# A change to a kernel

A Trainium2 kernel in raw Bass. Each change is traced through the code before it is run; then its result is given, and at the end why.

## The inputs

The reference program's inputs, by name, type and shape:

~~~text
x: float32 [3125, 256]
src: int32 [50000]
dst: int32 [50000]
edge_attr_2: float32 [50000, 2]
L0_gnn_W1: float32 [256, 128]
L0_gnn_b1: float32 [128]
L0_gnn_W2: float32 [128, 256]
L0_gnn_b2: float32 [256]
L1_gnn_W_forward: float32 [64, 256]
L1_gnn_W_reverse: float32 [64, 256]
L1_gnn_attn_forward: float32 [1, 4, 64]
L2_gnn_W0: float32 [256, 256]
L2_gnn_al0: float32 [4, 64]
L2_gnn_ar0: float32 [4, 64]
L2_gnn_W1: float32 [256, 256]
L2_gnn_al1: float32 [4, 64]
L2_gnn_ar1: float32 [4, 64]
L2_gnn_W2: float32 [256, 256]
L2_gnn_al2: float32 [4, 64]
L2_gnn_ar2: float32 [4, 64]
L3_gnn_W: float32 [256, 256]
L3_gnn_att_src: float32 [4, 64]
L3_gnn_att_dst: float32 [4, 64]
L3_gnn_bias: float32 [256]
~~~

## The kernel

This version passes the check below. Parts that the changes do not touch are left out, as marked.

~~~python
from contextlib import ExitStack
import concourse.bass as bass
from concourse import mybir
from concourse.alu_op_type import AluOpType as ALU
ACT = mybir.ActivationFunctionType
AX = mybir.AxisListType
F32 = mybir.dt.float32
F16 = mybir.dt.float16
BF16 = mybir.dt.bfloat16
I32 = mybir.dt.int32
U32 = mybir.dt.uint32
RMAX = bass.bass_isa.ReduceOp.max
P = 128
N = 3125
E = 50000
NB = -(-N // P)
NP = NB * P
T = 392
GT = 14
G = T // GT
SLOTS = 4
RING = GT // 2
TC = T // 4
# ... lines 24 to 27 left out
H = 4
D = 64
DW = D + 1
# ... lines 31 to 34 left out
    def __init__(self, sem, n=0):
        self.sem, self.n = sem, n
    def add(self, ins, by=1):
# ... lines 38 to 45 left out
class Scope:
    def __init__(self, nc, ctx, tag):
        self.nc, self.ctx, self.tag, self.sems = nc, ctx, tag, []
        ctx.callback(self.release)
    def release(self):
        nums = sorted(x.num for x in self.sems)
        while nums:
            k = 1
            while k < len(nums) and nums[k] == nums[0] + k:
                k += 1
            self.nc.gpsimd.sem_clear(range(nums[0], nums[0] + k))
            nums = nums[k:]
        for x in self.sems:
            self.nc.release_semaphore(x)
    def sb(self, name, shape, dt):
        return self.ctx.enter_context(self.nc.sbuf_tensor(f"{self.tag}_{name}", shape, dt))
    def ps(self, name, shape, dt=F32):
        return self.ctx.enter_context(self.nc.psum_tensor(f"{self.tag}_{name}", shape, dt))
    def sem(self, name):
        self.sems.append(self.nc.alloc_semaphore(f"{self.tag}_{name}"))
        return self.sems[-1]
    def pool_dma_sem(self, name):
        return self.nc.alloc_semaphore(f"{self.tag}_{name}")
def flat(ap):
    return ap.rearrange("p a f -> p (a f)")
def spread(ap, n, width):
    return ap.rearrange("p (n o) -> p n o", o=1).to_broadcast([P, n, width])
def rows_of(ap):
    return ap.rearrange("(b p) f -> p b f", p=P)
LG = 16
NLG = 26
TILES = LG * NLG
class Records:
    def __init__(self, nc, ctx):
        self.dram = nc.dram_tensor("records", (P * TILES, 4), F32).ap()
        self.rec = ctx.enter_context(nc.sbuf_tensor("rec", [P, T, 4], F32))
        self.place = ctx.enter_context(nc.sbuf_tensor("place", [P, T], U32))
        self.tile_block = ctx.enter_context(nc.sbuf_tensor("tile_block", [P, TILES], I32))
# ... lines 84 to 91 left out
def load_nodes(nc, x, x_in, w, w_in, ident):
    with ExitStack() as ctx:
        s = Scope(nc, ctx, "load")
        zeroed, x_loaded, ident_set = s.sem("zeroed"), s.sem("x_loaded"), s.sem("ident_set")
        block = ctx.enter_context(nc.Block())
        @block.vector
        def _(dve):
            dve.memset(x[:, NB - 1, :], 0.0).then_inc(zeroed, 1)
        @block.sync
        def _(sync):
            full = (NB - 1) * P
            sync.dma_start(x[:, 0:NB - 1, :], rows_of(x_in[0:full, :])).then_inc(x_loaded, 16)
            sync.wait_ge(zeroed, 1)
            sync.dma_start(x[0:N - full, NB - 1, :], x_in[full:N, :]).then_inc(x_loaded, 16)
            sync.dma_start(w[:], w_in.rearrange("(k p) n -> p k n", p=P)).then_inc(x_loaded, 16)
            sync.wait_ge(x_loaded, 48)
        @block.gpsimd
        def _(pool):
            pool.memset(ident[:], 0.0).then_inc(ident_set, 1)
            pool.wait_ge(ident_set, 1)
            pool.affine_select(out=ident[:], in_=ident[:], compare_op=ALU.not_equal, fill=1.0, base=0,
                               pattern=[[-1, P]], channel_multiplier=1).then_inc(ident_set, 1)
            pool.wait_ge(ident_set, 2)
NG = 5
BG = NB // NG
def normalise(nc, tag, x, h, records=None):
    with ExitStack() as ctx:
# ... lines 119 to 127 left out
        block = ctx.enter_context(nc.Block())
# ... lines 129 to 131 left out
        def _(pool):
            if records is not None:
                scatter_records(pool, records, 12)
        @block.vector
        def _(dve):
            dve.memset(eps[:], 1e-5).then_inc(eps_set, 1)
            for g in range(NG + 1):
                if g < NG:
                    for b in range(g * BG, (g + 1) * BG):
                        dve.bn_stats(stats[:, b, :], x[:, b, :]).then_inc(stats_ready, 1)
                    dve.wait_ge(stats_ready, (g + 1) * BG)
                    for b in range(g * BG, (g + 1) * BG):
                        dve.bn_aggr(mv[:, b, :], stats[:, b, :]).then_inc(mv_ready, 1)
                if g >= 1:
                    at = group(g - 1)
                    dve.wait_ge(sd_ready, g)
                    dve.reciprocal(rstd[:, at], sd[:, at]).then_inc(rstd_ready, 1)
                    dve.wait_ge(rstd_ready, g)
                    dve.scalar_tensor_tensor(shift[:, at], mv[:, at, 0], -1.0, rstd[:, at], ALU.mult, ALU.mult).then_inc(shift_ready, 1)
        @block.scalar
        def _(act):
            act.wait_ge(eps_set, 1)
            for g in range(NG + 1):
                if g < NG:
                    act.wait_ge(mv_ready, (g + 1) * BG)
                    act.activation(sd[:, group(g)], mv[:, group(g), 1], ACT.Sqrt, bias=eps[:, 0:1]).then_inc(sd_ready, 1)
                if g >= 1:
                    act.wait_ge(shift_ready, g)
                    for b in range((g - 1) * BG, g * BG):
                        act.activation(h[:, b, :], x[:, b, :], ACT.Relu, bias=shift[:, b:b + 1],
# ... lines 162 to 170 stand in the diff
        raw = s.sb("raw", [P, kk * P], F32) if stacked else None
        vectors = s.sb("vectors", [P, 2, H * D], F32) if full > width else None
        products = s.sb("products", [P, 2, kk, H * D], F32) if full > width else None
        turned = s.sb("turned", [P, UN, kk * P], F32)
        bias_all = s.sb("bias_all", [P, 1, 256], F32) if biased else None
        bias_in, bias_added = s.sem("bias_in"), s.sem("bias_added")
        ps_t = s.ps("ps_t", [P, UN, 512])
        ps_o = s.ps("ps_o", [P, UN, 512])
        w_in, w_ready, w_turned, w_multiplied = s.sem("w_in"), s.sem("w_ready"), s.sem("w_turned"), s.sem("w_multiplied")
        turn_ready, turn_copied, made, taken = (s.sem(n) for n in (
            "turn_ready", "turn_copied", "made", "taken"))
        block = ctx.enter_context(nc.Block())
        @block.sync
        def _(sync):
            if biased:
                sync.dma_start(bias_all[:, 0, :], biased[1].rearrange("(a n) -> a n", a=1).to_broadcast([P, 256])).then_inc(bias_in, 16)
            if stacked:
                sync.dma_start(raw[0:64, :], stacked[0]).then_inc(w_in, 16)
                sync.dma_start(raw[64:P, :], stacked[1]).then_inc(w_in, 16)
# ... lines 190 to 198 stand in the diff
                pool.wait_ge(bias_in, 16)
                for g in range(NG):
                    rows = biased[0][:, g * BG:(g + 1) * BG, :]
                    pool.tensor_tensor(rows, rows, bias_all[:].to_broadcast([P, BG, 256]), ALU.add).then_inc(bias_added, 1)
                pool.wait_ge(bias_added, NG)
            if records is not None:
                scatter_records(pool, records, 4 if biased else 16)
        @block.tensor
        def _(pe):
            if stacked:
                pe.wait_ge(w_in, 48)
                for k in range(kk):
                    last = pe.transpose(ps_o[:, 0, k * P:(k + 1) * P], raw[:, k * P:(k + 1) * P], ident[:])
                last.then_inc(w_turned, 1)
            for n in range(NB + 2):
                if n < NB:
                    if n >= UN:
                        pe.wait_ge(turn_copied, n - UN + 1)
                    for k in range(kk):
                        last = pe.transpose(ps_t[:, n % UN, k * P:(k + 1) * P], h[:, n, k * P:(k + 1) * P], ident[:])
                    last.then_inc(turn_ready, 1)
# ... lines 220 to 234 stand in the diff
                    last.then_inc(made, 1)
        @block.scalar
        def _(act):
            for n in range(NB):
                act.wait_ge(turn_ready, n + 1)
                if n >= UN:
                    act.wait_ge(made, n - UN + 1)
                act.copy(turned[:, n % UN, :], ps_t[:, n % UN, 0:kk * P]).then_inc(turn_copied, 1)
        @block.vector
        def _(dve):
            if stacked:
                dve.wait_ge(w_turned, 1)
                dve.tensor_copy(w[:, :, 0:width], ps_o[:, 0, 0:kk * P].rearrange("p (k n) -> p k n", k=kk)).then_inc(w_ready, 1)
                dve.wait_ge(w_ready, 1)
                by_head = [P, kk, H, D]
                for k in range(2):
                    dve.tensor_tensor(products[:, k].rearrange("p c (h d) -> p c h d", h=H),
# ... lines 252 to 262 stand in the diff
                    dve.tensor_reduce(w[:, :, width + k * H:width + (k + 1) * H], products[:, k].rearrange("p c (h d) -> p c h d", h=H),
# ... lines 264 to 278 stand in the diff
        zeros_set = s.sem("zeros_set")
        block = ctx.enter_context(nc.Block())
        @block.vector
        def _(dve):
            dve.memset(zeros[:].bitcast(U32), 0).then_inc(zeros_set, 1)
        @block.scalar
        def _(act):
            act.wait_ge(zeros_set, 1)
            for q in range(ZD):
                act.dma_start(table.rearrange("(q p w) -> q p w", q=ZD, p=P)[q], zeros[:, 0:ZW]).then_inc(table_zero, 16)
def adjacency(nc, src, dst, attr, table, table_zero, zeros, room, key_rows, ident, dinv, records):
    with ExitStack() as ctx:
        s = Scope(nc, ctx, "adj")
        src_i = s.sb("src_i", [P, T], I32)
# ... lines 293 to 296 left out
        spare = s.sb("spare", [P, T], F32)
        after = s.sb("after", [P, P], BF16)
        pair = s.sb("pair", [P, 4], BF16)
        rows = s.sb("rows", [P, SLOTS, GT * P], F32)
        same = s.sb("same", [P, RING * (GT + 2), P], BF16)
        own = s.sb("own", [P, 2, RING, P], BF16)
# ... lines 303 to 312 left out
        nothing = s.sb("nothing", [P, P], BF16)
# ... lines 314 to 317 left out
        ps_t = s.ps("ps_t", [P, 4, P])
        ps_deg = s.ps("ps_deg", [P, 512])
        ps = s.ps("ps", [P, SLOTS, 512])
        at = s.sb("at", [P, T, 2], F32)
# ... lines 322 to 332 left out
        before = s.sb("before", [P, NB], F32)
# ... lines 334 to 339 left out
        attr_in, empty_set, empty_out, step_s, held_ready, held_summed, ends_ready, ends_turned, beyond_ready, beyond_summed, ranked = (
# ... lines 341 to 352 left out
        block = ctx.enter_context(nc.Block())
        @block.sync
        def _(sync):
            sync.dma_start(src_i[:], src).then_inc(edges_in, 16)
            sync.dma_start(dst_i[:], dst).then_inc(edges_in, 16)
            sync.dma_start(at[:], attr.rearrange("p (t c) -> p t c", c=2)).then_inc(attr_in, 16)
# ... lines 359 to 364 left out
            with sync.Fori(0, CELL_TURNS) as i:
                for u in range(SLOTS):
                    sync.wait_ge(row_free, i * SLOTS + u + 1)
                    sync.sem_inc(sp_pass, 1)
                    sync.dma_start(rows[:, u, :], key_rows[bass.ds((i * SLOTS + u) * GT, GT), :]
                                   .rearrange("(a t) p -> a (t p)", a=1).to_broadcast([P, GT * P])).then_inc(row_in[u], 16)
# ... lines 371 to 405 left out
        def _(pe):
# ... lines 407 to 409 left out
            for c in range(4):
                last = pe.transpose(ps_t[0:TC, c, :], key[:, c * TC:(c + 1) * TC], ident[:])
            last.then_inc(keys_turned, 1)
# ... lines 413 to 415 left out
            def rank_sums():
# ... lines 417 to 420 left out
                pe.transpose(ps_r[0:NB, 0, 0:P], records.ends[:], ident[:]).then_inc(ends_turned, 1)
# ... lines 422 to 424 left out
            def turn(i):
                for u in range(SLOTS):
# ... lines 427 to 429 left out
                    for half in range(2):
                        for r in range(RING):
# ... lines 432 to 434 left out
                            for k in range(j, GT):
                                last = pe.matmul(ps[:, u, 2 * k:2 * k + 2], same[:, r * GT + k, :], equal,
                                                 start=(j == 0 and k == 0), stop=False, skip_group_check=True)
                            if r < RING - 1:
                                last.then_inc(same_used, 1)
                        last.then_inc(same_used, 1)
# ... lines 441 to 446 left out
                    last.then_inc(counted, 1)
# ... lines 448 to 610 left out
TURN = CS * CBLK
# ... lines 612 to 617 left out
        ps = s.ps("ps", [P, TURN, 512])
# ... lines 619 to 622 left out
        block = ctx.enter_context(nc.Block())
        tab = table.rearrange("(b p) d -> p b d", p=P)
        @block.gpsimd
        def _(pool):
            scatter_records(pool, records, 88)
        @block.sync
        def _(sync):
            with sync.Fori(0, TURNS) as i:
                for u in range(CS):
                    sync.wait_ge(chunk_free, i * CS + u + 1)
                    sync.sem_inc(sp_pass, 1)
                    sync.dma_start(cols[:, u], tab[:, :, bass.ds((i * CS + u) * CW, CW)]).then_inc(chunk_in[u], 16)
            sync.wait_ge(chunk_free, TURNS * CS + 1)
            sync.dma_start(cols[:, 0, :, 0:P], tab[:, :, TURNS * TURN * P:NB * P]).then_inc(chunk_in[0], 16)
# ... lines 637 to 658 left out
        def _(dve):
            dve.sem_inc(bank_free, TURN)
            step = Count(dve_step)
            with dve.Fori(0, TURNS) as i:
                step.enter(i, TURN * per)
                for bank in range(TURN):
                    dve.wait_ge(summed, i * TURN + bank + 1)
                    emit(dve, bass.ds(i * TURN + bank, 1), ps[:, bank, :], step, tensors)
                    dve.sem_inc(bank_free, 1)
                step.leave(TURNS)
            dve.wait_ge(summed, NB)
            emit(dve, slice(NB - 1, NB), ps[:, 0, :], step, tensors)
# ... lines 671 to 673 left out
        rest = s.sb("rest", [P, NB, width], F32)
        step, hi_done, mid_done = s.sem("step"), s.sem("hi_done"), s.sem("mid_done")
        block = ctx.enter_context(nc.Block())
        groups = [slice(g * BG, (g + 1) * BG) for g in range(NG)]
        @block.gpsimd
        def _(pool):
            scatter_records(pool, records, 8)
        @block.vector
        def _(dve):
            for b in groups:
                dve.tensor_tensor(scaled[:, b, :], feats[:, b, :], spread(dinv[:, b], BG, width), ALU.mult).then_inc(step, 1)
            for g, b in enumerate(groups):
                dve.wait_ge(hi_done, g + 1)
                dve.tensor_tensor(rest[:, b, :], scaled[:, b, :], parts[:, b, 0:width], ALU.subtract).then_inc(step, 1)
            for g, b in enumerate(groups):
                dve.wait_ge(mid_done, g + 1)
                dve.tensor_tensor(parts[:, b, 2 * width:], rest[:, b, :], parts[:, b, width:2 * width], ALU.subtract).then_inc(step, 1)
            dve.wait_ge(step, 3 * NG)
        @block.scalar
        def _(act):
            for g, b in enumerate(groups):
                act.wait_ge(step, g + 1)
                act.copy(parts[:, b, 0:width], scaled[:, b, :]).then_inc(hi_done, 1)
            for g, b in enumerate(groups):
                act.wait_ge(step, NG + g + 1)
                act.copy(parts[:, b, width:2 * width], rest[:, b, :]).then_inc(mid_done, 1)
# ... lines 700 to 702 left out
        scaled = s.sb("scaled", [P, NB, width], F32)
        parts = s.sb("parts", [P, NB, 3 * width], BF16)
        next_parts = s.sb("next_parts", [P, NB, 3 * width], BF16)
        bias_all = s.sb("bias_all", [P, width], F32)
        bias_in = s.sem("bias_in")
# ... lines 708 to 710 left out
            def _(sync):
                sync.dma_start(bias_all[:], bias.rearrange("(a n) -> a n", a=1).to_broadcast([P, width])).then_inc(bias_in, 16)
                sync.wait_ge(bias_in, 16)
# ... lines 714 to 742 left out
BANKS = 6
# ... lines 744 to 751 left out
        block = ctx.enter_context(nc.Block())
        @block.sync
        def _(sync):
            sync.dma_start(rows_of(node_rows), rows[:]).then_inc(written, 16)
            sync.wait_ge(written, 16)
        @block.gpsimd
        def _(pool):
            scatter_records(pool, records, 4)
def edge_layer(nc, records, node_rows, ident, x):
    with ExitStack() as ctx:
# ... lines 762 to 792 left out
        ps = s.ps("ps", [P, BANKS, 512])
# ... lines 794 to 799 left out
        block = ctx.enter_context(nc.Block())
        @block.sync
        def _(sync):
            sync.wait_ge(records.scattered, T * 16)
            sync.dma_start(rec[:], records.dram.rearrange("(p j) c -> p j c", p=P)).then_inc(rec_in, 16)
        @block.gpsimd
        def _(pool):
            pool.iota(number_i[:], pattern=[[1, P]], base=0, channel_multiplier=0).then_inc(number_set, 1)
            scatter_records(pool, records, T)
            pool.wait_ge(rec_in, 16)
            for g in range(NLG):
                u = g % ROWS_RING
                if g >= ROWS_RING:
                    pool.wait_ge(row_free, g - ROWS_RING + 1)
                for k in range(LG):
                    j = g * LG + k
                    pool.indirect_dma_start(out=row[:, u, k, :], out_offset=None, in_=node_rows,
                                            in_offset=bass.IndirectOffsetOnAxis(rec[:, j, 0:1].bitcast(U32), 0),
                                            bounds_check=NP - 1).then_inc(gathered[u], 16)
# ... lines 819 to 885 left out
        def _(dve):
# ... lines 887 to 892 left out
            def own():
# ... lines 894 to 901 left out
            dve.tensor_scalar(away_from[:], rec[:, :, 1], -1.0, None, ALU.mult).then_inc(hot_const, 1)
# ... lines 903 to 922 left out
            def scores(g):
# ... lines 924 to 932 left out
                if g >= 1:
                    dve.wait_ge(turned, g)
                dve.tensor_reduce(top[:], score[:, v].rearrange("p k h -> p h k"), AX.X, ALU.max).then_inc(top_ready, 1)
            def best_so_far(g):
                dve.wait_ge(turned, g + 1)
                link(dve.tensor_reduce(new[:, g % 2:g % 2 + 1], ps_m[0:H, 0, 0:P], AX.X, ALU.max))
                link(dve.tensor_tensor(best[:, g + 1:g + 2], new[:, g % 2:g % 2 + 1], best[:, g:g + 1], ALU.max))
                dve.tensor_scalar(diag[:, g % 2, :], ident[0:H, 0:H], best[:, g + 1:g + 2], None, ALU.mult).then_inc(diag_ready, 1)
            def relative(g):
# ... lines 942 to 946 left out
                dve.tensor_tensor(low[:, v], score[:, v], m_all[:, g:g + 1, :].to_broadcast([P, LG, H]), ALU.subtract).then_inc(low_ready, 1)
                if g >= 1:
                    dve.tensor_tensor(fall[:, g, :], m_all[:, g - 1, :], m_all[:, g, :], ALU.subtract).then_inc(grow_ready, 1)
            def products(g):
# ... lines 951 to 953 left out
                items = [P, 2, H, D]
                for k in (slice(k, k + 2) for k in range(0, LG, 2)):
                    dve.tensor_tensor(heads[:, k, :, 0:D], msg[:, v, k, :].rearrange("p k (o d) -> p k o d", o=1).to_broadcast(items),
                                      heads[:, k, :, D:DW].to_broadcast(items), ALU.mult).then_inc(value_ready, 1)
            def blocks_of(g):
                _, at = nc.values_load_multi_w_load_instructions(records.tile_block[0:1, g * LG:(g + 1) * LG],
                                                                 engines=(mybir.EngineType.DVE,), min_val=0, max_val=NB - 1)
                return at
            def add(g, k, at):
# ... lines 963 to 970 left out
                dve.tensor_tensor(place, place, ps[:, j % BANKS, 0:MW], ALU.add).then_inc(bank_free, 1)
                dve.wait_ge(bank_free, j + 1)
            for g in range(NLG):
                at = blocks_of(g - 1) if g >= 1 else None
# ... lines 975 to 989 left out
            at = blocks_of(NLG - 1)
# ... lines 991 to 1015 left out
            for g in range(NG):
                b = slice(BG * g, BG * (g + 1))
                do(dve.tensor_tensor(x[:, b, :].rearrange("p b (h d) -> p b h d", h=H), x[:, b, :].rearrange("p b (h d) -> p b h d", h=H),
                                     heads[:, b, :, 0:D], ALU.add))
            own()
def attention_messages(nc, a, x, h, ident, records):
    node_rows = nc.dram_tensor("node_rows", (NP, F1), F32).ap()
    normalise(nc, "n1", x, h, records)
    with ExitStack() as ctx:
        rows = ctx.enter_context(nc.sbuf_tensor("l1_rows", [P, NB, F1], F32))
        project(nc, "pl", h, 2, None, 2 * D, rows, ident, (a["L1_gnn_W_forward"], a["L1_gnn_W_reverse"]),
                shared=a["L1_gnn_attn_forward"], records=records)
        source_rows(nc, rows, node_rows, records)
    edge_layer(nc, records, node_rows, ident, x)
HW = 3 * DW
WIDTHS = [4] * 4 + [3] * 3
WIDE = 4
CHUNKS = len(WIDTHS)
FIRST = [sum(WIDTHS[:i]) for i in range(CHUNKS + 1)]
GB = max(WIDTHS)
GC = GB * P
ITEMS = CHUNKS * H
SIZES = [4] * 4 + [3] * 3
UB = max(SIZES)
NU = len(SIZES)
UNITS = [(sum(SIZES[:q]), SIZES[q]) for q in range(NU)]
MASKS = 4
GROUPS = [(0, 8), (8, 16), (16, NB)]
LAST_UNIT = [1, 3, 6]
REACH = 80.0
TINY = 1e-37
# ... lines 1047 to 1055 stand in the diff
        cen = s.sb("cen", [P, NB, H], F32)
        z = s.sb("z", [P, NB, H], F32)
# ... lines 1058 to 1091 stand in the diff
            def do(ins):
                step.add(ins)
# ... lines 1094 to 1106 stand in the diff
            link(dve.scalar_tensor_tensor(mid[:], ext_all[:, 0:4], -REACH, mid[:], ALU.add, ALU.max))
            mid_all = mid[:].rearrange("p (o h) -> p o h", o=1).to_broadcast([P, NB, H])
            do(dve.tensor_tensor(cen[:], el, mid_all, ALU.subtract))
            assert step.n == CEN
            link(dve.tensor_tensor(z[:], er, mid_all, ALU.add))
            link(dve.tensor_scalar(z2[:], z[:], 0.2, None, ALU.mult))
            link(dve.tensor_tensor(top[:], z[:], z2[:], ALU.max))
            do(dve.tensor_tensor(z[:], z[:], top[:], ALU.subtract))
# ... lines 1115 to 1161 stand in the diff
                if 1 <= n <= 10:
                    rest_of(n - 1)
# ... lines 1164 to 1181 stand in the diff
        self.er = s.sb("er", [P, 2, GC], F32)
        self.col_in = [s.sem(f"col_in{g}") for g in range(len(GROUPS))]
        self.er_in = [s.sem(f"er_in{k}") for k in range(2)]
        self.tab = table.rearrange("(b p) d -> p b d", p=P)
        self.er_v = er_rows.rearrange("(b h) p -> h b p", h=H)
    def load_cols(self, sync, g, i):
        lo, hi = GROUPS[g]
        sync.dma_start(self.cols[:, lo:hi, 0:WIDTHS[i] * P], self.tab[:, lo:hi, FIRST[i] * P:FIRST[i + 1] * P]).then_inc(self.col_in[g], 16)
    def load_er(self, sync, n):
        i, k = divmod(n, H)
        sync.dma_start(self.er[:, n % 2, 0:WIDTHS[i] * P].rearrange("p (b q) -> p b q", b=WIDTHS[i]),
                       self.er_v[k:k + 1, FIRST[i]:FIRST[i + 1], :].to_broadcast([P, WIDTHS[i], P])).then_inc(self.er_in[n % 2], 16)
def attend(nc, tag, columns, t, parts, h, ident, residual, loops=None, last_x=None):
    with ExitStack() as ctx:
        s = Scope(nc, ctx, tag)
        cols, er, col_in, er_in = columns.cols, columns.er, columns.col_in, columns.er_in
        side = s.sb("side", [P, MASKS, UB, GC], F16)
        pos = s.sb("pos", [P, MASKS, UB, GC], F16)
        taken = s.sb("taken", [P, 2, GB, 2 * HW], F32)
        total = s.sb("total", [P, GB, DW], F32)
        bound = s.sb("bound", [P, GB], F32)
        rden = s.sb("rden", [P, GB], F32)
        eye = s.sb("eye", [P, P], F16) if loops is not None else None
        ps = s.ps("ps", [P, 2 * GB, 512])
        side_ready, pos_ready, masks_ready, masks_free, evacuated, taken_free, looped, finished, step_s, pe_pass = (
            s.sem(n) for n in ("side_ready", "pos_ready", "masks_ready", "masks_free", "evacuated", "taken_free", "looped",
                               "finished", "step", "pe_pass"))
        block = ctx.enter_context(nc.Block())
        @block.sync
        def _(sync):
            for n in range(ITEMS):
                i, k = divmod(n, H)
                if k == H - 1 and i + 1 < CHUNKS:
                    for g, (lo, hi) in enumerate(GROUPS):
                        sync.wait_ge(masks_ready, n * NU + LAST_UNIT[g] + 1)
                        columns.load_cols(sync, g, i + 1)
                if n + 2 < ITEMS:
                    sync.wait_ge(side_ready, (n + 1) * NU)
                    columns.load_er(sync, n + 2)
        @block.tensor
        def _(pe):
            pe.sem_inc(masks_free, MASKS)
            def item(n, k, nblk):
                pe.wait_ge(evacuated, n + 1)
                pe.sem_inc(pe_pass, 1)
                for q, (b0, nb) in enumerate(UNITS):
# ... lines 1228 to 1230 left out
                    for b in range(b0, b0 + nb):
                        for j in range(nblk):
# ... lines 1233 to 1235 left out
                            last = pe.matmul(bank[:, HW:2 * HW], side[:, slot, b - b0, j * P:(j + 1) * P], parts[:, b, 1, k, :],
                                             start=False, stop=(b == NB - 1), skip_group_check=True)
                    last.then_inc(masks_free, 1)
# ... lines 1239 to 1245 left out
        def _(act):
            def evacuate(n):
# ... lines 1248 to 1250 left out
                act.copy(taken[:, n % 2, 0:nblk, :], ps[:, GB * (n % 2):GB * (n % 2) + nblk, 0:2 * HW]).then_inc(evacuated, 1)
            act.sem_inc(evacuated, 2)
            for n in range(ITEMS):
                k, width = n % H, WIDTHS[n // H] * P
                act.wait_ge(er_in[n % 2], (n // 2 + 1) * 16)
                for q, (b0, nb) in enumerate(UNITS):
                    slot = (n * NU + q) % MASKS
                    act.wait_ge(masks_free, n * NU + q + 1)
                    for b in range(b0, b0 + nb):
                        last = act.activation(side[:, slot, b - b0, 0:width], er[:, n % 2, 0:width], ACT.Sigmoid,
                                              bias=t["elb"][:, b, k:k + 1], scale=STEEP)
                    last.then_inc(side_ready, 1)
# ... lines 1263 to 1266 left out
        def _(dve):
            step = Count(step_s)
            own = Count(looped)
# ... lines 1270 to 1283 left out
            def scale(n):
                rows, at, k, nblk = places(n)
                dve.wait_ge(step.sem, step.n)
                step.add(dve.tensor_tensor(third(n, 0), third(n, 0), spread(t["vs"][:, k, rows, :].rearrange("p b s -> p (b s)"), 2 * nblk, DW), ALU.mult))
            def both(n):
                rows, at, k, nblk = places(n)
# ... lines 1290 to 1292 left out
            def invert(n):
                rows, at, k, nblk = places(n)
# ... lines 1295 to 1298 left out
            def divide(n):
                rows, at, k, nblk = places(n)
# ... lines 1301 to 1304 left out
            def add(n):
                rows, at, k, nblk = places(n)
# ... lines 1307 to 1311 left out
            def positive(n, q):
# ... lines 1313 to 1315 left out
                if k == 0:
# ... lines 1317 to 1319 left out
                    if loops is not None:
# ... lines 1321 to 1323 left out
                        dve.wait_ge(own.sem, own.n)
                dve.wait_ge(side_ready, n * NU + q + 1)
                dve.tensor_tensor(pos[:, slot, 0:nb, 0:width], cols[:, b0:b0 + nb, 0:width], side[:, slot, 0:nb, 0:width], ALU.mult).then_inc(pos_ready, 1)
            def negative(n, q):
# ... lines 1328 to 1330 left out
                dve.tensor_tensor(side[:, slot, 0:nb, 0:width], cols[:, b0:b0 + nb, 0:width], pos[:, slot, 0:nb, 0:width],
                                  ALU.subtract).then_inc(masks_ready, 1)
            dve.sem_inc(taken_free, 2)
            if loops is not None:
                own.add(dve.tensor_copy(eye[:], ident[:]))
                dve.wait_ge(own.sem, own.n)
# ... lines 1337 to 1347 left out
            for part in (both, invert, divide, add):
                part(ITEMS - 2)
            for part in (add_middle, add_low, scale, both, invert, divide, add):
                part(ITEMS - 1)
            dve.wait_ge(step.sem, step.n)
            if loops is None:
                if last_x is not None:
                    dve.scalar_tensor_tensor(last_x[:], h[:], 0.0, last_x[:], ALU.max, ALU.add).then_inc(finished, 1)
                else:
                    dve.tensor_scalar(h[:], h[:], 0.0, None, ALU.max).then_inc(finished, 1)
                dve.wait_ge(finished, 1)
def gat_layer(nc, tag, table, er_rows, h, ident, weights, att_src, att_dst, residual, x=None, bias=None, last_x=None):
    with ExitStack() as ctx:
        s = Scope(nc, ctx, tag)
        t = {k: s.sb(k, [P, NB, H], F32) for k in ("elb", "u", "u2")}
        t["er_el"] = s.sb("er_el", [P, 2, NB, H], F32)
# ... lines 1364 to 1375 stand in the diff
    table = cells[0:NP * NP].rearrange("(s d) -> s d", d=NP)
    key_rows = nc.dram_tensor("key_rows", (T, P), F32).ap()
    er_rows = nc.dram_tensor("er_rows", (NB * H, P), F32).ap()
    with ExitStack() as ctx:
        x = ctx.enter_context(nc.sbuf_tensor("x", [P, NB, 256], F32))
        h = ctx.enter_context(nc.sbuf_tensor("h", [P, NB, 256], F32))
        ident = ctx.enter_context(nc.sbuf_tensor("ident", [P, P], F32))
        c_rec = ctx.enter_context(ExitStack())
        records = Records(nc, c_rec)
        with ExitStack() as c0:
            dinv = c0.enter_context(nc.sbuf_tensor("dinv", [P, NB], F32))
            f1 = c0.enter_context(nc.sbuf_tensor("f1", [P, NB, 128], F32))
            with ExitStack() as c1:
                zeros = c1.enter_context(nc.sbuf_tensor("zeros", [P, ZW + ZW % 2], F16))
                w1 = c1.enter_context(nc.sbuf_tensor("w1", [P, 2, 128], F32))
                table_zero = nc.alloc_semaphore("table_zero")
                load_nodes(nc, x, a["x"], w1, a["L0_gnn_W1"], ident)
                zero_table(nc, zeros, cells, table_zero)
                normalise(nc, "n0", x, h)
                project(nc, "p0", h, 2, None, 128, f1, ident, None, w1)
                adjacency(nc, a["src"], a["dst"], a["edge_attr_2"], cells, table_zero, zeros, h, key_rows, ident, dinv, records)
            gcn_layers(nc, table, f1, 128, dinv, a["L0_gnn_b1"], records)
            project(nc, "p1", f1, 1, a["L0_gnn_W2"], 256, x, ident, added=True, biased=(x, a["L0_gnn_b2"]), records=records)
        attention_messages(nc, a, x, h, ident, records)
        c_rec.close()
        normalise(nc, "n2", x, h)
        for n in range(3):
            gat_layer(nc, f"g{n}", table, er_rows, h, ident, a[f"L2_gnn_W{n}"], a[f"L2_gnn_al{n}"], a[f"L2_gnn_ar{n}"], n < 2,
# ... lines 1404 to 1407 left out
def store(nc, x, out):
    with ExitStack() as ctx:
        s = Scope(nc, ctx, "store")
        stored = s.sem("stored")
        with nc.Block() as block:
            @block.sync
            def _(sync):
                full = (NB - 1) * P
                sync.dma_start(rows_of(out[0:full, :]), x[:, 0:NB - 1, :]).then_inc(stored, 16)
                sync.dma_start(out[full:N, :], x[0:N - full, NB - 1, :]).then_inc(stored, 16)
                sync.wait_ge(stored, 32)
# ... lines 1419 to 1433 left out
~~~

## The check

Each version is built for the chip and then run in the instruction-level simulator with its race detector on. The run must end, and the outputs must be finite and agree with the reference within bounds. A version can fail by a data race, a semaphore race, a deadlock, NaN or inf, wrong values, a read of memory that it has not written, or a refusal by the build. The simulator fills memory that was never written with NaN and refuses most reads of bytes that still belong to an earlier tile.

## Change 1, to the kernel above

~~~diff
--- before.py
+++ after.py
@@ -162,9 +162,9 @@
                                        scale=rstd[:, b:b + 1]).then_inc(h_done, 1)
             act.wait_ge(h_done, NB)
 UN = 4
-def project(nc, tag, h, kk, weights, width, out, ident, stacked=None, loaded=None, attention=None, shared=None,
+def project(nc, tag, h, kk, weights, width, out, ident, stacked=None, loaded=None, shared=None,
             added=False, biased=None, records=None):
-    full = width + (2 * H if attention or shared is not None else 0)
+    full = width + (2 * H if shared is not None else 0)
     with ExitStack() as ctx:
         s = Scope(nc, ctx, tag)
         w = loaded if loaded is not None else s.sb("w", [P, kk, full], F32)
@@ -190,9 +190,6 @@
                 sync.dma_start(vectors[:, 0, :], shared.rearrange("o h d -> o (h d)").to_broadcast([P, H * D])).then_inc(w_in, 16)
             elif loaded is None:
                 sync.dma_start(w[:, :, 0:width], weights.rearrange("(k p) n -> p k n", p=P)).then_inc(w_in, 16)
-            if attention:
-                for k in range(2):
-                    sync.dma_start(vectors[:, k, :], attention[k].rearrange("h (o d) -> o (h d)", o=1).to_broadcast([P, width])).then_inc(w_in, 16)
         @block.gpsimd
         def _(pool):
             if biased:
@@ -220,15 +217,13 @@
                 if n == 1:
                     if stacked:
                         pe.wait_ge(w_ready, 3)
-                    elif attention:
-                        pe.wait_ge(w_ready, 2)
                     elif loaded is None:
                         pe.wait_ge(w_in, 16)
                 if n >= 2:
                     b = n - 2
                     pe.wait_ge(turn_copied, b + 1)
                     if b >= UN:
-                        pe.wait_ge(taken, (b - UN + 1) * (2 if attention else 1))
+                        pe.wait_ge(taken, b - UN + 1)
                     for k in range(kk):
                         last = pe.matmul(ps_o[:, b % UN, 0:full], turned[:, b % UN, k * P:(k + 1) * P], w[:, k, :],
                                          start=(k == 0), stop=(k == kk - 1))
@@ -252,11 +247,6 @@
                                       w[:, :, k * D:(k + 1) * D].rearrange("p c (o d) -> p c o d", o=1).to_broadcast(by_head),
                                       vectors[:, 0, :].rearrange("p (o h d) -> p o h d", o=1, h=H).to_broadcast(by_head),
                                       ALU.mult).then_inc(w_multiplied, 1)
-            if attention:
-                dve.wait_ge(w_in, 48)
-                for k in range(2):
-                    dve.tensor_tensor(products[:, k], w[:, :, 0:width], vectors[:, k:k + 1, :].to_broadcast([P, kk, width]),
-                                      ALU.mult).then_inc(w_multiplied, 1)
             if full > width:
                 for k in range(2):
                     dve.wait_ge(w_multiplied, k + 1)
@@ -264,15 +254,12 @@
                                       AX.X, ALU.add).then_inc(w_ready, 1)
             for n in range(NB):
                 dve.wait_ge(made, n + 1)
-                own = width if attention else full
                 if added:
                     dve.wait_ge(bias_added, n // BG + 1)
-                    dve.tensor_tensor(out[:, n, 0:own], out[:, n, 0:own], ps_o[:, n % UN, 0:own], ALU.add).then_inc(taken, 1)
+                    dve.tensor_tensor(out[:, n, 0:full], out[:, n, 0:full], ps_o[:, n % UN, 0:full], ALU.add).then_inc(taken, 1)
                 else:
-                    dve.tensor_copy(out[:, n, 0:own], ps_o[:, n % UN, 0:own]).then_inc(taken, 1)
-                if attention:
-                    dve.tensor_copy(attention[2][:, :, n, :], ps_o[:, n % UN, width:full].rearrange("p (k h) -> p k h", k=2)).then_inc(taken, 1)
-            dve.wait_ge(taken, NB * (2 if attention else 1))
+                    dve.tensor_copy(out[:, n, 0:full], ps_o[:, n % UN, 0:full]).then_inc(taken, 1)
+            dve.wait_ge(taken, NB)
 def zero_table(nc, zeros, table, table_zero):
     with ExitStack() as ctx:
         s = Scope(nc, ctx, "zero")
@@ -1047,9 +1034,17 @@
 STEEP = 2.0 ** 60
 assert FIRST[CHUNKS] == NB and sum(SIZES) == NB and (H * NU) % MASKS == 0
 assert set(WIDTHS[:WIDE]) == {WIDTHS[0]} and set(WIDTHS[WIDE:]) == {WIDTHS[WIDE]}
-def attention_terms(nc, tag, ident, t, er_rows):
+def gat_terms(nc, tag, h, weights, att_src, att_dst, t, parts, er_rows, columns, ident, x=None, bias=None):
+    full = 256 + 2 * H
     with ExitStack() as ctx:
         s = Scope(nc, ctx, tag)
+        turned = s.sb("turned", [P, NB, 256], F32)
+        w = s.sb("w", [P, 2, full], F32)
+        whole = s.sb("whole", [P, 3, 5, H, DW], F32)
+        spare = whole[:].rearrange("p a b h d -> p (a b h d)")
+        vectors = spare[:, 0:512].rearrange("p (v n) -> p v n", v=2)
+        products = spare[:, 512:1536].rearrange("p (v k n) -> p v k n", v=2, k=2)
+        bias_all = s.sb("bias_all", [P, 1, 256], F32) if x is not None else None
         ext = s.sb("ext", [P, 12], F32)
         ext_all = s.sb("ext_all", [P, 8], F32)
         mid = s.sb("mid", [P, H], F32)
@@ -1058,34 +1053,94 @@
         z2 = s.sb("z2", [P, NB, H], F32)
         top = s.sb("top", [P, NB, H], F32)
         er_t = s.sb("er_t", [P, P], F32)
-        ps = s.ps("ps", [P, 512])
-        step_s, ext_ready, ext_done, er_turned, er_copied, er_out, exps = (s.sem(n) for n in (
-            "step", "ext_ready", "ext_done", "er_turned", "er_copied", "er_out", "exps"))
+        first_sign = s.sb("first_sign", [P, 1], F32)
+        ps_e = s.ps("ps_e", [P, 512])
+        ps_o = s.ps("ps_o", [P, 2, 1536])
+        (w_in, bias_in, w_multiplied, w_ready, turn_ready, turn_copied, terms_made, terms_copied, features_made, bias_added, step_s,
+         ext_ready, ext_done, er_turned, er_copied, er_out, exps) = (s.sem(n) for n in (
+             "w_in", "bias_in", "w_multiplied", "w_ready", "turn_ready", "turn_copied", "terms_made", "terms_copied", "features_made",
+             "bias_added", "step", "ext_ready", "ext_done", "er_turned", "er_copied", "er_out", "exps"))
+        scaled, column_set, hi_done, rest_done, mid_done, lo_done, sign_loaded = (
+            s.sem(n) for n in ("scaled", "column_set", "hi_done", "rest_done", "mid_done", "lo_done", "sign_loaded"))
         er, el = t["er_el"][:, 0], t["er_el"][:, 1]
         elb, u, u2, vs = (t[k] for k in ("elb", "u", "u2", "vs"))
+        items = [(g, side) for g in range(5) for side in range(2)]
+        CEN, ZV, Z2V = 7, 11, 12
         block = ctx.enter_context(nc.Block())
+        def part(n, j):
+            g, side = items[n]
+            return parts[:, 5 * g:5 * g + 5, side, :, j * DW:(j + 1) * DW]
         @block.sync
         def _(sync):
+            sync.dma_start(w[:, :, 0:256], weights.rearrange("(k p) n -> p k n", p=P)).then_inc(w_in, 16)
+            for v, att in enumerate((att_dst, att_src)):
+                sync.dma_start(vectors[:, v, :], att.rearrange("h (o d) -> o (h d)", o=1).to_broadcast([P, 256])).then_inc(w_in, 16)
+            if x is not None:
+                sync.dma_start(bias_all[:, 0, :], bias.rearrange("(a n) -> a n", a=1).to_broadcast([P, 256])).then_inc(bias_in, 16)
+            for g in range(len(GROUPS)):
+                columns.load_cols(sync, g, 0)
             sync.wait_ge(er_copied, 1)
             sync.dma_start(er_rows, er_t[0:NB * H, :]).then_inc(er_out, 16)
             sync.wait_ge(er_out, 16)
+            columns.load_er(sync, 0)
+            columns.load_er(sync, 1)
         @block.gpsimd
         def _(pool):
             pool.wait_ge(ext_ready, 1)
             pool.partition_all_reduce(ext_all[:], ext[:, 0:8], P, RMAX).then_inc(ext_done, 1)
         @block.tensor
         def _(pe):
-            pe.transpose(ps[0:NB * H, 0:P], er.rearrange("p b h -> p (b h)"), ident[:]).then_inc(er_turned, 1)
-        CEN, ZV, Z2V = 7, 11, 12
+            for m in range(len(PAIRS) + BEHIND):
+                if m < len(PAIRS):
+                    if m >= 3:
+                        pe.wait_ge(turn_copied, m - 2)
+                    for b in PAIRS[m]:
+                        for k in range(2):
+                            at = m % 3 * 512 + b % 2 * 256 + k * P
+                            last = pe.transpose(ps_o[:, 1, at:at + P], h[:, b, k * P:(k + 1) * P], ident[:])
+                    last.then_inc(turn_ready, 1)
+                if m >= BEHIND:
+                    if m == BEHIND:
+                        pe.wait_ge(w_ready, 2)
+                    pe.wait_ge(turn_copied, m - BEHIND + 1)
+                    for b in PAIRS[m - BEHIND]:
+                        for k in range(2):
+                            last = pe.matmul(ps_e[:, b * 2 * H:(b + 1) * 2 * H], turned[:, b, k * P:(k + 1) * P], w[:, k, 256:full],
+                                             start=(k == 0), stop=(k == 1))
+            last.then_inc(terms_made, 1)
+            for b in range(NB):
+                if b >= 10 and b % 5 == 0:
+                    pe.wait_ge(scaled, 2 * (b // 5 - 1))
+                for k in range(2):
+                    last = pe.matmul(ps_o[:, b // 5 % 2, b % 5 * 256:(b % 5 + 1) * 256], turned[:, b, k * P:(k + 1) * P], w[:, k, 0:256], start=(k == 0), stop=(k == 1))
+                if b % 5 == 4:
+                    last.then_inc(features_made, 1)
+                if b == 4:
+                    pe.wait_ge(terms_copied, 1)
+                    pe.transpose(ps_e[0:NB * H, 256:256 + P], er.rearrange("p b h -> p (b h)"), ident[:]).then_inc(er_turned, 1)
         @block.scalar
         def _(act):
+            for m, pair in enumerate(PAIRS):
+                act.wait_ge(turn_ready, m + 1)
+                act.copy(turned[:, pair[0]:pair[-1] + 1, :].rearrange("p b f -> p (b f)"),
+                         ps_o[:, 1, m % 3 * 512:m % 3 * 512 + 256 * len(pair)]).then_inc(turn_copied, 1)
             act.wait_ge(step_s, CEN)
             act.activation(u[:], cen[:], ACT.Exp).then_inc(exps, 1)
             act.activation(u2[:], cen[:], ACT.Exp, scale=0.2).then_inc(exps, 1)
             act.wait_ge(step_s, Z2V)
             act.activation(vs[:, :, :, 0], z[:].rearrange("p b h -> p h b"), ACT.Exp).then_inc(exps, 1)
             act.activation(vs[:, :, :, 1], z2[:].rearrange("p b h -> p h b"), ACT.Exp).then_inc(exps, 1)
+            for n in range(11):
+                if n < 10:
+                    act.wait_ge(scaled, n + 1)
+                    act.wait_ge(column_set, n + 1)
+                    act.copy(part(n, 0), whole[:, n % 3]).then_inc(hi_done, 1)
+                if n >= 1:
+                    act.wait_ge(rest_done, n)
+                    act.copy(part(n - 1, 1), whole[:, (n - 1) % 3]).then_inc(mid_done, 1)
             act.wait_ge(exps, 4)
+            act.activation(first_sign[:], elb[:, 0, 0:1], ACT.Sigmoid).then_inc(sign_loaded, 1)
+            act.wait_ge(sign_loaded, 1)
         @block.vector
         def _(dve):
             step = Count(step_s)
@@ -1094,13 +1149,28 @@
             def link(ins):
                 step.add(ins)
                 dve.wait_ge(step.sem, step.n)
+            dve.wait_ge(w_in, 48)
+            for v in range(2):
+                dve.tensor_tensor(products[:, v], w[:, :, 0:256], vectors[:, v:v + 1, :].to_broadcast([P, 2, 256]), ALU.mult).then_inc(w_multiplied, 1)
+            for v in range(2):
+                dve.wait_ge(w_multiplied, v + 1)
+                dve.tensor_reduce(w[:, :, 256 + v * H:256 + (v + 1) * H], products[:, v].rearrange("p c (h d) -> p c h d", h=H),
+                                  AX.X, ALU.add).then_inc(w_ready, 1)
+            if x is not None:
+                dve.wait_ge(bias_in, 16)
+                for g in range(NG):
+                    rows = x[:, g * BG:(g + 1) * BG, :]
+                    dve.tensor_tensor(rows, rows, bias_all[:].to_broadcast([P, BG, 256]), ALU.add).then_inc(bias_added, 1)
+            dve.wait_ge(terms_made, 1)
+            dve.tensor_copy(t["er_el"][:], ps_e[:, 0:NB * 2 * H].rearrange("p (b v h) -> p v b h", v=2, h=H)).then_inc(terms_copied, 1)
+            dve.wait_ge(terms_copied, 1)
             by_head = el.rearrange("p b h -> p h b")
             do(dve.tensor_reduce(ext[:, 0:4], by_head, AX.X, ALU.max))
             link(dve.tensor_reduce(ext[:, 8:12], by_head, AX.X, ALU.min))
             dve.tensor_scalar(ext[:, 4:8], ext[:, 8:12], -1.0, None, ALU.mult).then_inc(ext_ready, 1)
             do(dve.tensor_scalar(elb[:], el, STEEP, None, ALU.mult))
             dve.wait_ge(er_turned, 1)
-            dve.tensor_copy(er_t[0:NB * H, :], ps[0:NB * H, 0:P]).then_inc(er_copied, 1)
+            dve.tensor_copy(er_t[0:NB * H, :], ps_e[0:NB * H, 256:256 + P]).then_inc(er_copied, 1)
             dve.wait_ge(ext_done, 1)
             link(dve.tensor_tensor(mid[:], ext_all[:, 0:4], ext_all[:, 4:8], ALU.subtract))
             link(dve.tensor_scalar(mid[:], mid[:], 0.5, None, ALU.mult))
@@ -1115,47 +1185,26 @@
             assert step.n == ZV
             do(dve.tensor_tensor(z2[:], z2[:], top[:], ALU.subtract))
             assert step.n == Z2V
-            dve.wait_ge(step.sem, step.n)
-def weighted_features(nc, tag, feat, t, parts, columns):
-    with ExitStack() as ctx:
-        s = Scope(nc, ctx, tag)
-        whole = s.sb("whole", [P, 2, 5, H, DW], F32)
-        rest = s.sb("rest", [P, 2, 5, H, DW], F32)
-        first_sign = s.sb("first_sign", [P, 1], F32)
-        scaled, column_set, hi_done, rest_done, mid_done, lo_done, sign_loaded = (
-            s.sem(n) for n in ("scaled", "column_set", "hi_done", "rest_done", "mid_done", "lo_done", "sign_loaded"))
-        block = ctx.enter_context(nc.Block())
-        items = [(g, side) for g in range(5) for side in range(2)]
-        @block.sync
-        def _(sync):
-            columns.load_er(sync, 0)
-            for g in range(len(GROUPS)):
-                columns.load_cols(sync, g, 0)
-            columns.load_er(sync, 1)
-        def part(n, j):
-            g, side = items[n]
-            return parts[:, 5 * g:5 * g + 5, side, :, j * DW:(j + 1) * DW]
-        @block.vector
-        def _(dve):
             def column(n):
                 g, side = items[n]
-                w = t["u"] if side == 0 else t["u2"]
-                if n >= 2:
-                    dve.wait_ge(hi_done, n - 1)
-                    dve.wait_ge(rest_done, n - 1)
-                b = slice(5 * g, 5 * g + 5)
-                dve.tensor_tensor(whole[:, n % 2, :, :, 0:D].rearrange("p b h d -> p (b h) d"), feat[:, b, :].rearrange("p b (h d) -> p (b h) d", h=H),
-                                  spread(w[:, b, :].rearrange("p b h -> p (b h)"), 5 * H, D), ALU.mult).then_inc(scaled, 1)
-                dve.tensor_copy(whole[:, n % 2, :, :, D], w[:, 5 * g:5 * g + 5, :]).then_inc(column_set, 1)
+                weight = u if side == 0 else u2
+                dve.wait_ge(features_made, g + 1)
+                dve.wait_ge(exps, side + 1)
+                if n >= 3:
+                    dve.wait_ge(lo_done, n - 2)
+                dve.tensor_tensor(whole[:, n % 3, :, :, 0:D].rearrange("p b h d -> p (b h) d"),
+                                  ps_o[:, g % 2, 0:5 * 256].rearrange("p (n d) -> p n d", d=D),
+                                  spread(weight[:, 5 * g:5 * g + 5, :].rearrange("p b h -> p (b h)"), 5 * H, D), ALU.mult).then_inc(scaled, 1)
+                dve.tensor_copy(whole[:, n % 3, :, :, D], weight[:, 5 * g:5 * g + 5, :]).then_inc(column_set, 1)
             def rest_of(n):
                 dve.wait_ge(hi_done, n + 1)
-                if n >= 2:
-                    dve.wait_ge(mid_done, n - 1)
-                    dve.wait_ge(lo_done, n - 1)
-                dve.tensor_tensor(rest[:, n % 2], whole[:, n % 2], part(n, 0), ALU.subtract).then_inc(rest_done, 1)
+                dve.wait_ge(column_set, n + 1)
+                dve.tensor_tensor(whole[:, n % 3], whole[:, n % 3], part(n, 0), ALU.subtract).then_inc(rest_done, 1)
             def low(n):
                 dve.wait_ge(mid_done, n + 1)
-                dve.tensor_tensor(part(n, 2), rest[:, n % 2], part(n, 1), ALU.subtract).then_inc(lo_done, 1)
+                dve.wait_ge(rest_done, n + 1)
+                dve.tensor_tensor(part(n, 2), whole[:, n % 3], part(n, 1), ALU.subtract).then_inc(lo_done, 1)
+            dve.wait_ge(w_ready, 2)
             for n in range(12):
                 if n < 10:
                     column(n)
@@ -1164,18 +1213,11 @@
                 if n >= 2:
                     low(n - 2)
             dve.wait_ge(lo_done, 10)
-        @block.scalar
-        def _(act):
-            for n in range(11):
-                if n < 10:
-                    act.wait_ge(scaled, n + 1)
-                    act.wait_ge(column_set, n + 1)
-                    act.copy(part(n, 0), whole[:, n % 2]).then_inc(hi_done, 1)
-                if n >= 1:
-                    act.wait_ge(rest_done, n)
-                    act.copy(part(n - 1, 1), rest[:, (n - 1) % 2]).then_inc(mid_done, 1)
-            act.activation(first_sign[:], t["elb"][:, 0, 0:1], ACT.Sigmoid).then_inc(sign_loaded, 1)
-            act.wait_ge(sign_loaded, 1)
+            dve.wait_ge(step.sem, step.n)
+            if x is not None:
+                dve.wait_ge(bias_added, NG)
+BEHIND = 4
+PAIRS = [range(b, min(b + 2, NB)) for b in range(0, NB, 2)]
 class Columns:
     def __init__(self, s, table, er_rows):
         self.cols = s.sb("cols", [P, NB, GC], F16)
@@ -1364,12 +1406,7 @@
         t["vs"] = s.sb("vs", [P, H, NB, 2], F32)
         parts = s.sb("parts", [P, NB, 2, H, HW], BF16)
         columns = Columns(s, table, er_rows)
-        with ExitStack() as inner:
-            feat = h if x is not None else inner.enter_context(nc.sbuf_tensor(tag + "_feat", [P, NB, 256], F32))
-            project(nc, tag + "p", h, 2, weights, 256, feat, ident, attention=(att_dst, att_src, t["er_el"]),
-                    biased=(x, bias) if x is not None else None)
-            attention_terms(nc, tag + "t", ident, t, er_rows)
-            weighted_features(nc, tag + "w", feat, t, parts, columns)
+        gat_terms(nc, tag + "t", h, weights, att_src, att_dst, t, parts, er_rows, columns, ident, x, bias)
         attend(nc, tag + "a", columns, t, parts, h, ident, residual, x, last_x)
 def program(nc, a, out):
     cells = nc.dram_tensor("table", (TAB,), F16).ap()
~~~

### Trace

**Step 1. The hunks.**
- Hunks 1 to 5, `project`: the `attention` branches go (DMAs, `w_ready` 2, `products`, the doubled `taken`).
- Hunk 6: `attention_terms` becomes `gat_terms`, with SBUF `turned`, `w`, `whole` (three slots), `bias_all`. `vectors` and `products` alias `whole`.
- Hunk 7: PSUM `ps_e`, `ps_o`, new semaphores, sync loads, PE transposes and matmuls, ACT copies, the `part` copies.
- Hunk 8: DVE forms `w[:, :, 256:264]`, adds the bias and copies `ps_e` to `er_el`. `er_t` is copied from `ps_e[.., 256:384]`.
- Hunks 9 and 10: `column` reads `ps_o`, `rest` is folded into `whole`, `BEHIND` and `PAIRS` are added.
- Hunk 11: `gat_layer` calls `gat_terms` alone; `feat` goes.

**Step 2. `project`.** The remaining calls p0, p1 and pl never passed `attention`, so `own` was `full` and `taken` counted one per block. They build the same instructions.

**Step 3. SBUF space, bytes per partition.** Live outside `gat_terms`:
- `x`, `h`: 51,200; `ident`: 512
- `elb`, `u`, `u2`, `er_el`, `vs`: 2,800
- `parts`: 25·2·4·195·2 = 78,000
- `cols`: 25,600; `er`: 4,096

These sum to 162,208. `gat_terms` adds `turned` 25,600, `w` 2,112, `whole` 15,600, `bias_all` 1,024, `ext`/`ext_all`/`mid` 96, `cen`/`z`/`z2`/`top` 1,600, `er_t` 512 and `first_sign` 4, together 46,548. The total is 208,756. The Trainium skill, "SBUF — State Buffer", gives about 208 KiB usable, which leaves about 4,000 bytes. The passing `attend` adds 32,768 + 12,480 + 1,040 + 32 + 256 = 46,576 on the same base, 28 bytes more. Padding per tensor is not printed. PSUM takes 1 + 6 = 7 of 8 banks: `ps_e` one bank, `ps_o[:, 0]` three, `ps_o[:, 1]` three.

**Step 4. The transpose ring.** `PAIRS` has 13 entries, the last holding only block 24. Pair m uses bank m % 3 of `ps_o[:, 1]`.
- m = 0: columns 0 to 511.
- m = 3: bank 0 again, after `turn_copied` ≥ 1, the copy of pair 0.
- m = 12: bank 0, columns 0 to 255, after `turn_copied` ≥ 10, the copy of pair 9; ACT copies 256 columns.

While PE writes bank m % 3, ACT can hold only pairs m−1 and m−2, in other banks. The ring is closed.

**Step 5. The terms in `ps_e`.** Block b writes columns 8b to 8b+7, up to 199, after `turn_copied` ≥ m − 3 and `w_ready` ≥ 2. Does `start=(k == 0)` spoil another block? The Trainium skill, "PSUM — Partial Sum Buffer", states that a first matmul clears the bank's bits but not its data, and that matmuls complete in program order. Each group ends with k = 1 before the next opens, so the sums stand. `terms_made` sits on the last matmul, at m = 16, whose `turn_ready` instruction is an earlier one. The layout `(b v h)` has v = 0 from `att_dst`, the `er` half as before.

**Step 6. The second use of `ps_e`.** The `er` transpose waits on `terms_copied` ≥ 1, which ends the DVE read of the bank and the write of `er`. Its output is 100 partitions, columns 256 to 383. The DVE copy waits on `er_turned`, so no two engines meet in this bank.

**Step 7. Features in `ps_o`.** Group g goes to slot g % 2, 1,280 of 1,536 columns, and each 256-column output lies inside one bank. Can group 1 overwrite slot 1 under an ACT copy? PE has passed `turn_copied` ≥ 13 at m = 16, so all copies are complete. For reuse, b = 10 waits `scaled` ≥ 2 (group 0), b = 15 waits ≥ 4 (group 1), b = 20 waits ≥ 6 (group 2). `column(n)` waits `features_made` ≥ g + 1, and its one PSUM input is legal on DVE. PE and DVE always work in opposite slots.

**Step 8. The alias in `whole`.** `spare` holds 3,900 elements. `vectors` and `products` cover 0 to 1,535, which is slot 0 (0 to 1,299) and part of slot 1. The multiplies wait `w_in` ≥ 48, all three DMAs. The reduces wait `w_multiplied`, and `dve.wait_ge(w_ready, 2)` precedes `column(0)`. Each slot is fully rewritten (`0:D` and `D`) before ACT reads it. No stale value survives.

**Step 9. The three-slot ring.**
- n = 0: `column(0)` writes slot 0. ACT waits `scaled` ≥ 1 and `column_set` ≥ 1.
- n = 1: `rest_of(0)` subtracts in place after `hi_done` ≥ 1, so ACT has finished reading.
- n = 2: `low(0)` waits `mid_done` ≥ 1 and `rest_done` ≥ 1.
- n = 3: `column(3)` waits `lo_done` ≥ 1, which follows both ACT reads of slot 0.
- n = 9: `column(9)` waits `lo_done` ≥ 7, from `low(6)`, the last user of slot 0.

ACT's hi copy n needs `column(n)`, and its mid copy n−1 needs `rest_of(n−1)`, which needs the earlier hi copy and `column_set`, and stands behind `column(n)` on DVE. No cycle forms there.

**Step 10. `exps`.** `column` waits for 1 or 2 of four increments from one engine. The Trainium skill, "PSUM — Partial Sum Buffer", calls the ScalarE queue strict FIFO with updates fired on completion, so 1 means `u` and 2 means `u2`. The last activation reads `elb`, the third `step` increment, which ACT's wait for `CEN` = 7 covers. The new DVE instructions stay outside `step`, so `CEN`, `ZV` and `Z2V` hold.

**Step 11. Deadlock across engines.** DVE waits `terms_made`, which needs `w_ready`, issued earlier on DVE. PE at b = 4 waits `terms_copied`, then raises `er_turned` before any wait on `scaled`. ACT copies all 13 pairs before waiting on `step_s`. Each wait has its producer upstream.

**Step 12. DMAs.** `load_er` reads `er_rows` after `er_out` ≥ 16. `load_cols` and `load_er` keep their counts on `col_in` and `er_in`, only issued earlier. The waits on `col_in` in `attend` are left out.

**Step 13. `h` and `x`.** In the layer that is given `x`, `feat` was `h`, so `h` left holding the projection, and it now keeps the normalised input. Does `attend` read `h` there? The bodies of `divide` and `add` and the call's arguments are left out. The printed lines show `project` reading `h` and, with `x` given, overwriting it, so that layer's input was not kept as a residual. The bias add moves from Pool to DVE with the same slices and is closed by `bias_added` ≥ `NG`. Nothing else in the block touches `x`.

**Step 14. Weighing.** No fault follows from the printed lines. The riskiest new accesses are the reuse of the `ps_o` slots, closed by `pe.wait_ge(turn_copied, m - BEHIND + 1)` at m = 16 and `pe.wait_ge(scaled, 2 * (b // 5 - 1))`, and the alias in `whole`, closed by `dve.wait_ge(w_ready, 2)`. The remaining doubts are the 4 KiB SBUF margin and the unprinted use of `h`. The version is expected to pass.

Verdict before the run: it passes the check (chance of passing: 77 in 100).

### Result

The version passed the check.

## Why change 1 passed

A near version failed with a data race:

~~~text
PsumBankConflict: PSUM bank conflict (core 0): Activation READ(g0t_ps_t) and the earlier PE WRITE(g0t_ps_t) both use PSUM bank 0, partitions 0-31, and nothing orders them: the earlier instruction is PE instruction #5707 and engine Activation is only synchronized with PE instructions through #5705.
Prior Instruction I-21876 :  PE Matmult out=[dt.float32@g0t_ps_t_set+384:[[1024, 128], [1, 128]]] in=[dt.float32@ident_set:[[128, 128], [1, 128]], dt.float32@h_set+384:[[6400, 128], [1, 128]]] start_tensor_calc=True stop_tensor_calc=True is_transpose=True tile_size=(128, 128) tile_position=(0, 0)  update:S[g0t_turn_ready]++1
[cut]
~~~

From that version to this one (the hunks that bear on the fault; 2 others are left out):

~~~diff
--- before.py
+++ after.py
@@ -1055,7 +1055,6 @@
         er_t = s.sb("er_t", [P, P], F32)
         first_sign = s.sb("first_sign", [P, 1], F32)
-        ps_t = s.ps("ps_t", [P, 4, 256])
         ps_e = s.ps("ps_e", [P, 512])
-        ps_o = s.ps("ps_o", [P, 10, 256])
+        ps_o = s.ps("ps_o", [P, 2, 1536])
         (w_in, bias_in, w_multiplied, w_ready, turn_ready, turn_copied, terms_made, terms_copied, features_made, bias_added, step_s,
          ext_ready, ext_done, er_turned, er_copied, er_out, exps) = (s.sem(n) for n in (
@@ -1092,18 +1091,21 @@
         @block.tensor
         def _(pe):
-            for n in range(NB + BEHIND):
-                if n < NB:
-                    if n >= 4:
-                        pe.wait_ge(turn_copied, n - 3)
-                    pe.transpose(ps_t[:, n % 4, 0:P], h[:, n, 0:P], ident[:])
-                    pe.transpose(ps_t[:, n % 4, P:2 * P], h[:, n, P:2 * P], ident[:]).then_inc(turn_ready, 1)
-                if n >= BEHIND:
-                    b = n - BEHIND
-                    if b == 0:
+            for m in range(len(PAIRS) + BEHIND):
+                if m < len(PAIRS):
+                    if m >= 3:
+                        pe.wait_ge(turn_copied, m - 2)
+                    for b in PAIRS[m]:
+                        for k in range(2):
+                            at = m % 3 * 512 + b % 2 * 256 + k * P
+                            last = pe.transpose(ps_o[:, 1, at:at + P], h[:, b, k * P:(k + 1) * P], ident[:])
+                    last.then_inc(turn_ready, 1)
+                if m >= BEHIND:
+                    if m == BEHIND:
                         pe.wait_ge(w_ready, 2)
-                    pe.wait_ge(turn_copied, b + 1)
-                    for k in range(2):
-                        last = pe.matmul(ps_e[:, b * 2 * H:(b + 1) * 2 * H], turned[:, b, k * P:(k + 1) * P], w[:, k, 256:full],
-                                         start=(k == 0), stop=(k == 1))
+                    pe.wait_ge(turn_copied, m - BEHIND + 1)
+                    for b in PAIRS[m - BEHIND]:
+                        for k in range(2):
+                            last = pe.matmul(ps_e[:, b * 2 * H:(b + 1) * 2 * H], turned[:, b, k * P:(k + 1) * P], w[:, k, 256:full],
+                                             start=(k == 0), stop=(k == 1))
             last.then_inc(terms_made, 1)
             for b in range(NB):
@@ -1119,7 +1121,8 @@
         @block.scalar
         def _(act):
-            for n in range(NB):
-                act.wait_ge(turn_ready, n + 1)
-                act.copy(turned[:, n, :], ps_t[:, n % 4, :]).then_inc(turn_copied, 1)
+            for m, pair in enumerate(PAIRS):
+                act.wait_ge(turn_ready, m + 1)
+                act.copy(turned[:, pair[0]:pair[-1] + 1, :].rearrange("p b f -> p (b f)"),
+                         ps_o[:, 1, m % 3 * 512:m % 3 * 512 + 256 * len(pair)]).then_inc(turn_copied, 1)
             act.wait_ge(step_s, CEN)
             act.activation(u[:], cen[:], ACT.Exp).then_inc(exps, 1)
@@ -1214,5 +1217,6 @@
             if x is not None:
                 dve.wait_ge(bias_added, NG)
-BEHIND = 8
+BEHIND = 4
+PAIRS = [range(b, min(b + 2, NB)) for b in range(0, NB, 2)]
 class Columns:
     def __init__(self, s, table, er_rows):
~~~

The weakest place is the hand-over of PSUM between PE and the engine that empties it. The Trainium skill, "PSUM — Partial Sum Buffer", states the rule: two engines must be kept apart per bank and quadrant, even at different addresses. The message applies the same rule.

In the near version `ps_t` is `[P, 4, 256]`, so a slot is 1 KiB and slots 0 and 1 share bank 0. The PE write in the message is at `g0t_ps_t_set+384` from `h_set+384`: block 1, second half, slot 1. The ACT read is likely the copy of slot 0, which waits for `turn_ready` ≥ 1 and so covers PE through #5705, short of #5707. The wait `pe.wait_ge(turn_copied, n - 3)` guards reuse of a slot, not the neighbour in its bank.

The passing version puts both blocks of a pair in one bank through `at = m % 3 * 512 + b % 2 * 256 + k * P`, and raises `turn_ready` once, after the pair's last transpose. `pe.wait_ge(turn_copied, m - 2)` then guards reuse of a whole bank.

The near `ps_o` of `[P, 10, 256]` has its middle at column 1,280, inside a bank; the lines that used it are not printed, and a conflict there is not run. `[P, 2, 1536]` gives each half three banks.

The trace in hindsight. Step 4 decided it: it placed pair m in bank m % 3 and the ACT copies of pairs m−1 and m−2 in other banks. Steps 3 and 7 closed the feature slots, three banks each.

Step 13 rested on left-out lines: which layer receives `x`, and how `attend` uses `h`. Step 12 rested on unprinted `col_in` waits. Step 10 inferred completion order on ScalarE from a FIFO queue.

The pass settles the SBUF fit (208,756 bytes recounted) for the build, and the use of `h` for the simulator's outputs. Behaviour on the chip is not run.

To carry over. When a PSUM ring between PE and ScalarE or VectorE has slots that are not a multiple of 512 fp32 columns, map each slot to its 2 KiB banks and check that the waits separate writer and reader per bank, not per slot.
